# Attention-phase row-maximum staging buffers: from per-item rotating tiles to two permanent tiles zeroed once

A Trainium2 kernel in Tile, reviewed for correctness before it was run.

## The reference

~~~python
import numpy as np
import jax
import jax.numpy as jnp
def _softmax(x, axis=-1):
    return jax.nn.softmax(x, axis=axis)
def _gelu(x):
    return jax.nn.gelu(x, approximate=True)
def _silu(x):
    return jax.nn.silu(x)
def _sigmoid(x):
    return jax.nn.sigmoid(x)
def _layernorm(x, axis=-1, eps=1e-05):
    m = jnp.mean(x, axis=axis, keepdims=True)
    v = jnp.var(x, axis=axis, keepdims=True)
    return (x - m) / jnp.sqrt(v + eps)
def _scatter_add(tgt, idx, src, axis=0):
    return tgt.at[idx].add(src)
def _segment_sum(src, seg, n):
    return jax.ops.segment_sum(src, seg, n)
kernel_name = 'mk_sandwich_d1_jaxref_r4_7a4c79'
def setup_inputs(seed: int=0):
    np.random.seed(seed)
    _w = jnp.asarray
    def _L0_attn_setup():
        import jax, jax.numpy as jnp
        import numpy as np
        B, N, D = (8, 256, 256)
        H = 16
        HD = D // H
        key = jax.random.key(seed)
        ks = jax.random.split(key, 5)
        s = 0.02
        return {'x': jax.random.normal(ks[0], (B, N, D), dtype=jnp.float32), 'w_attn': jax.random.normal(ks[1], (D, 3 * D), dtype=jnp.float32) * s, 'b_attn': jnp.zeros((3 * D,), dtype=jnp.float32), 'w_proj': jax.random.normal(ks[2], (D, D), dtype=jnp.float32) * s, 'b_proj': jnp.zeros((D,), dtype=jnp.float32)}
    _L0_attn_in = _L0_attn_setup()
    def _L0_ffn_setup():
        import jax, jax.numpy as jnp
        import numpy as np
        D_IN, D_HID = (256, 1024)
        def _ternary(key, shape):
            return jax.random.randint(key, shape, -1, 2).astype(jnp.float32)
        def _tlin(x, w, s):
            return jnp.einsum('bsi,oi->bso', x, w) * s
        key = jax.random.key(seed)
        ks = jax.random.split(key, 12)
        inv = lambda fan: 1.0 / np.sqrt(fan).astype(np.float32)
        return {'x': jax.random.normal(ks[0], (4, 512, D_IN), dtype=jnp.float32), 'w1_w': _ternary(ks[1], (D_HID, D_IN)), 'w1_s': jax.random.uniform(ks[2], (D_HID,), dtype=jnp.float32) * inv(D_IN), 'w2_w': _ternary(ks[3], (D_HID, D_IN)), 'w2_s': jax.random.uniform(ks[4], (D_HID,), dtype=jnp.float32) * inv(D_IN), 'h1_w': _ternary(ks[5], (D_HID, D_HID)), 'h1_s': jax.random.uniform(ks[6], (D_HID,), dtype=jnp.float32) * inv(D_HID), 'h2_w': _ternary(ks[7], (D_HID, D_HID)), 'h2_s': jax.random.uniform(ks[8], (D_HID,), dtype=jnp.float32) * inv(D_HID), 'w3_w': _ternary(ks[9], (D_IN, D_HID)), 'w3_s': jax.random.uniform(ks[10], (D_IN,), dtype=jnp.float32) * inv(D_HID)}
    _L0_ffn_in = _L0_ffn_setup()
    _d = {'L0_attn_x': _L0_attn_in['x'], 'L0_attn_w_attn': _L0_attn_in['w_attn'], 'L0_attn_b_attn': _L0_attn_in['b_attn'], 'L0_attn_w_proj': _L0_attn_in['w_proj'], 'L0_attn_b_proj': _L0_attn_in['b_proj'], 'L0_ffn_w1_w': _L0_ffn_in['w1_w'], 'L0_ffn_w1_s': _L0_ffn_in['w1_s'], 'L0_ffn_w2_w': _L0_ffn_in['w2_w'], 'L0_ffn_w2_s': _L0_ffn_in['w2_s'], 'L0_ffn_h1_w': _L0_ffn_in['h1_w'], 'L0_ffn_h1_s': _L0_ffn_in['h1_s'], 'L0_ffn_h2_w': _L0_ffn_in['h2_w'], 'L0_ffn_h2_s': _L0_ffn_in['h2_s'], 'L0_ffn_w3_w': _L0_ffn_in['w3_w'], 'L0_ffn_w3_s': _L0_ffn_in['w3_s']}
    _x0 = _d['L0_attn_x']
    _d['L0_attn_x'] = jax.random.normal(jax.random.fold_in(jax.random.key(seed), 1), (1, 4096, 256), dtype=_x0.dtype)
    del _x0
    return _d
def reference(L0_attn_x, L0_attn_w_attn, L0_attn_b_attn, L0_attn_w_proj, L0_attn_b_proj, L0_ffn_w1_w, L0_ffn_w1_s, L0_ffn_w2_w, L0_ffn_w2_s, L0_ffn_h1_w, L0_ffn_h1_s, L0_ffn_h2_w, L0_ffn_h2_s, L0_ffn_w3_w, L0_ffn_w3_s):
    def _L0_attn_ref(x, w_attn, b_attn, w_proj, b_proj):
        import jax, jax.numpy as jnp
        import numpy as np
        B, N, D = (8, 256, 256)
        H = 16
        HD = D // H
        b, n, d = x.shape
        hd = d // H
        scale = hd ** (-0.5)
        qkv = x @ w_attn + b_attn
        q, k, v = jnp.split(qkv, 3, axis=-1)
        q = q.reshape(b, n, H, hd).transpose(0, 2, 1, 3)
        k = k.reshape(b, n, H, hd).transpose(0, 2, 1, 3)
        v = v.reshape(b, n, H, hd).transpose(0, 2, 1, 3)
        logits = jnp.einsum('bhqd,bhkd->bhqk', q, k) * scale
        causal = jnp.tril(jnp.ones((n, n), dtype=bool))
        logits = jnp.where(causal[None, None, :, :], logits, -jnp.inf)
        weights = jax.nn.softmax(logits, axis=-1)
        out = jnp.einsum('bhqk,bhkd->bhqd', weights, v)
        out = out.transpose(0, 2, 1, 3).reshape(b, n, d)
        return out @ w_proj + b_proj
    def _L0_ffn_ref(x, w1_w, w1_s, w2_w, w2_s, h1_w, h1_s, h2_w, h2_s, w3_w, w3_s):
        import jax, jax.numpy as jnp
        import numpy as np
        D_IN, D_HID = (256, 1024)
        def _ternary(key, shape):
            return jax.random.randint(key, shape, -1, 2).astype(jnp.float32)
        def _tlin(x, w, s):
            return jnp.einsum('bsi,oi->bso', x, w) * s
        h = jax.nn.silu(_tlin(x, w1_w, w1_s)) * _tlin(x, w2_w, w2_s)
        h = jax.nn.gelu(_tlin(h, h1_w, h1_s), approximate=False)
        h = jax.nn.gelu(_tlin(h, h2_w, h2_s), approximate=False)
        return _tlin(h, w3_w, w3_s)
    x = L0_attn_x
    x = x + _layernorm(_L0_attn_ref(_layernorm(x, axis=-1), L0_attn_w_attn, L0_attn_b_attn, L0_attn_w_proj, L0_attn_b_proj), axis=-1)
    x = x + _layernorm(_L0_ffn_ref(_layernorm(x, axis=-1), L0_ffn_w1_w, L0_ffn_w1_s, L0_ffn_w2_w, L0_ffn_w2_s, L0_ffn_h1_w, L0_ffn_h1_s, L0_ffn_h2_w, L0_ffn_h2_s, L0_ffn_w3_w, L0_ffn_w3_s), axis=-1)
    return x
_drawn_inputs = setup_inputs
def setup_inputs(seed=0):
    import zlib
    import numpy as np
    out = dict(_drawn_inputs(seed))
    spreads = {'L0_attn_b_attn': (0.0, 0.1), 'L0_attn_b_proj': (0.0, 0.1)}
    factors = {}
    for name, (base, spread) in spreads.items():
        noise = np.random.default_rng([zlib.crc32(name.encode()), seed]).standard_normal(out[name].shape)
        drawn = base * np.exp(spread * noise) if base else spread * noise
        out[name] = jnp.asarray(drawn.astype(out[name].dtype))
    for name, factor in factors.items():
        out[name] = (out[name] * factor).astype(out[name].dtype)
    return out
~~~

## The kernel before

This version deadlocked:

~~~text
DeadlockException: Deadlock detected!
Tile wc_w1_0_512_2501 (needed by I-2502, InstDMACopy from kernel.py::481) is waiting for a slot of tag 'wc' of pool 'wk2' (bufs=2); all of that tag's slots are held by wc_w1_0_0_1588, wc_w1_0_256_2060.
Tile x3_3237 (needed by I-3238, InstDMACopy from kernel.py::82) is waiting for a slot of tag 'x' of pool 'xpool' (bufs=2); all of that tag's slots are held by x0_2047, x2_1461.
Tile mcol_1_1_1280 (needed by I-1281, InstMemset from kernel.py::275) is waiting for a slot of tag 'mcol' of pool 'wk1' (bufs=1); all of that tag's slots are held by mcol_1_0_989.
If the tiles on a line above must be live at the same time, raise bufs= for their tag or give some of them another tag.
  line 739, in kernel: with tile.TileContext(nc) as tc:
~~~

~~~python
from collections import deque
from contextlib import ExitStack
import concourse.bass as bass
import concourse.tile as tile
from concourse import mybir
from concourse._compat import with_exitstack
from concourse.masks import make_identity
F32 = mybir.dt.float32
F32R = mybir.dt.float32r
AF = mybir.ActivationFunctionType
ALU = mybir.AluOpType
AX = mybir.AxisListType
PSUM = bass.MemoryType.PSUM
P = 128
QB = 512
NT = QB // P
NEG = -1.0e30
EPS = 1e-5
LAG = 2
LEAD = 3
class Background:
    def __init__(self):
        self.work = deque()
    def add(self, name, gen, size):
        self.work.append([name, gen, size])
    def step(self):
        while self.work:
            head = self.work[0]
            head[2] = max(head[2] - 1, 0)
            if next(head[1], False) is not False:
                return
            self.work.popleft()
    def pace(self, left):
        for _ in range(-(-sum(size for *_, size in self.work) // left)):
            self.step()
    def finish(self, name=None):
        while self.work and (name is None or any(w[0] == name for w in self.work)):
            self.step()
@with_exitstack
def sandwich_kernel(
    ctx: ExitStack,
    tc: tile.TileContext,
    x: bass.AP,
    w_attn: bass.AP,
    b_attn: bass.AP,
    w_proj: bass.AP,
    b_proj: bass.AP,
    w1: bass.AP,
    w1_s: bass.AP,
    w2: bass.AP,
    w2_s: bass.AP,
    h1: bass.AP,
    h1_s: bass.AP,
    h2: bass.AP,
    h2_s: bass.AP,
    w3: bass.AP,
    w3_s: bass.AP,
    out: bass.AP,
):
    nc = tc.nc
    S, D = x.shape
    F = w1.shape[1]
    H = 16
    HD = D // H
    HW = 32
    VW = HD + 1
    G = H // 4
    NB = S // QB
    DC = D // P
    FC = F // P
    SCALE = HD ** -0.5
    const = ctx.enter_context(tc.tile_pool(name="const", bufs=1))
    xpool = ctx.enter_context(tc.tile_pool(name="xpool", bufs=2))
    scratch = ctx.enter_context(
        tc.tile_pool(name="scratch", bufs=1, space=bass.MemoryType.DRAM)
    )
    stat = ctx.enter_context(tc.tile_pool(name="stat", bufs=3))
    def rows(src, j):
        return src[j * QB : (j + 1) * QB, :].rearrange("(t p) d -> p t d", p=P)
    def load_block(j, src=x):
        t = xpool.tile([P, NT, D], F32, tag="x", name=f"x{j}")
        nc.sync.dma_start(out=t, in_=rows(src, j))
        return t
    x1 = [
        scratch.tile([QB, D], F32, tag=f"x1_{j}", name=f"x1_{j}") for j in range(NB)
    ]
    xb = {0: load_block(0)}
    flag = ctx.enter_context(tc.tile_pool(name="flag", bufs=1)).tile(
        [1, 1], mybir.dt.int32, tag="flag", name="flag"
    )
    sources = {"w1": w1, "w2": w2, "h1": h1, "h2": h2, "w3": w3}
    rounded = {
        key: scratch.tile(list(src.shape), F32, tag=f"r_{key}", name=f"r_{key}")
        for key, src in sources.items()
    }
    ident = const.tile([P, P], F32, tag="ident", name="ident")
    make_identity(nc, ident)
    neghalf = const.tile([P, NT], F32, tag="neghalf", name="neghalf")
    nc.gpsimd.memset(neghalf, -0.5)
    def layernorm_stats(src, mv, t):
        st = stat.tile([P, nc.vector.BN_STATS_DIM], F32, tag="bn", name="bn")
        nc.vector.bn_stats(st, src)
        nc.vector.bn_aggr(mv[:, t, :], st)
    def layernorm_rstd(mv):
        ve = stat.tile([P, NT], F32, tag="ve", name="ve")
        nc.vector.tensor_scalar_add(ve, mv[:, :, 1], EPS)
        rstd = stat.tile([P, NT], F32, tag="rstd", name="rstd")
        nc.gpsimd.tensor_tensor(rstd, ve, neghalf, ALU.pow)
        return rstd
    def normalize(dst, src, mv, rstd, t, engine=nc.vector):
        engine.tensor_scalar(
            dst, src, mv[:, t, 0:1], rstd[:, t : t + 1], ALU.subtract, ALU.mult
        )
    with ExitStack() as actx:
        aw = actx.enter_context(tc.tile_pool(name="aw", bufs=1))
        kv = actx.enter_context(tc.tile_pool(name="kv", bufs=1))
        wk2 = actx.enter_context(tc.tile_pool(name="wk2", bufs=2))
        wk1 = actx.enter_context(tc.tile_pool(name="wk1", bufs=1))
        qp = actx.enter_context(tc.tile_pool(name="qp", bufs=6))
        ep = actx.enter_context(tc.tile_pool(name="ep", bufs=6))
        ps_s = actx.enter_context(tc.tile_pool(name="ps_s", bufs=2, space=PSUM))
        ps_av = actx.enter_context(tc.tile_pool(name="ps_av", bufs=1, space=PSUM))
        ps_m = actx.enter_context(tc.tile_pool(name="ps_m", bufs=3, space=PSUM))
        def bank(name):
            return ps_m.tile([P, 512], F32, tag="m", name=name)
        def two_banks(name):
            return ps_s.tile([P, 2, QB], F32, tag="s", name=name)
        wqk = aw.tile([P, DC, 2 * D], F32, tag="wqk", name="wqk")
        nc.scalar.dma_start(
            out=wqk, in_=w_attn[:, 0 : 2 * D].rearrange("(c p) f -> p c f", p=P)
        )
        wv = aw.tile([P, DC, D], F32, tag="wv", name="wv")
        nc.scalar.dma_start(
            out=wv, in_=w_attn[:, 2 * D : 3 * D].rearrange("(c p) f -> p c f", p=P)
        )
        bv = aw.tile([P, D], F32, tag="bv", name="bv")
        nc.scalar.dma_start(out=bv, in_=b_attn[2 * D : 3 * D].partition_broadcast(P))
        bqk = aw.tile([P, 2 * DC], F32, tag="bqk", name="bqk")
        nc.scalar.dma_start(out=bqk, in_=b_attn[0 : 2 * D].rearrange("(s p) -> p s", p=P))
        nc.vector.tensor_scalar(bqk[:, 0:DC], bqk[:, 0:DC], SCALE, None, ALU.mult)
        two = aw.tile([P, 1], F32, tag="two", name="two")
        nc.vector.tensor_reduce(
            two,
            ident.rearrange("p (h e) -> p h e", e=HW)[:, :, 0:2],
            AX.XY,
            ALU.add,
        )
        ones = aw.tile([P, P], F32R, tag="ones", name="ones")
        nc.vector.tensor_copy(ones, two.to_broadcast([P, P]))
        wp = aw.tile([P, DC, D], F32, tag="wp", name="wp")
        nc.scalar.dma_start(out=wp, in_=w_proj.rearrange("(c p) f -> p c f", p=P))
        bp = aw.tile([P, D], F32, tag="bp", name="bp")
        nc.scalar.dma_start(out=bp, in_=b_proj.partition_broadcast(P))
        mask = aw.tile([P, QB], F32, tag="mask", name="mask")
        nc.gpsimd.memset(mask, 0.0)
        nc.gpsimd.affine_select(
            out=mask[:, QB - P : QB],
            in_=mask[:, QB - P : QB],
            compare_op=ALU.is_ge,
            fill=NEG,
            base=0,
            pattern=[[-1, P]],
            channel_multiplier=1,
        )
        kT, vb, qT, mT = [], [], {}, {}
        halves_of = {
            (s, j): scratch.tile([2, D, QB], F32, tag=f"{s}_{j}", name=f"{s}h_{j}")
            for s in "qk"
            for j in range(NB)
        }
        def features(j, s, c):
            i = "qk".index(s)
            ps = two_banks(f"p{s}_{j}_{c}")[:, 0, :]
            for d in range(DC):
                nc.tensor.matmul(
                    ps,
                    lhsT=wqk[:, d, i * D + c * P : i * D + (c + 1) * P],
                    rhs=xTs[j][:, d, :],
                    start=(d == 0),
                    stop=(d == DC - 1),
                )
            full = wk1.tile([P, QB], F32, tag="full", name=f"full{s}_{j}_{c}")
            nc.scalar.activation(
                full,
                ps,
                AF.Identity,
                bias=bqk[:, i * DC + c : i * DC + c + 1],
                scale=1.0 if i else SCALE,
            )
            hi = wk1.tile([P, QB], F32R, tag="hi", name=f"hi{s}_{j}_{c}")
            nc.gpsimd.tensor_copy(hi, full)
            lo = wk1.tile([P, QB], F32R, tag="lo", name=f"lo{s}_{j}_{c}")
            nc.gpsimd.tensor_tensor(lo, full, hi, ALU.subtract)
            for half, part in enumerate((hi, lo)):
                nc.sync.dma_start(
                    out=halves_of[s, j][half, c * P : (c + 1) * P, :], in_=part.bitcast(F32)
                )
        def by_rows(tile_):
            return tile_.bitcast(F32).rearrange("(h s d) n -> h s d n", h=4, s=2)
        def queries(j, g):
            parts = []
            for half, tag in enumerate(("qh", "ql")):
                q = qp.tile([P, QB], F32R, tag=tag, name=f"{tag}_{j}_{g}")
                heads = halves_of["q", j][half, g * 64 : (g + 1) * 64, :].rearrange(
                    "(h d) n -> h d n", d=HD
                )
                nc.sync.dma_start(
                    out=by_rows(q), in_=heads[:, None].to_broadcast([4, 2, HD, QB])
                )
                parts.append(q)
            qT[j, g] = parts
        xTs = {}
        def prep(j):
            xj = xb[0] if j == 0 else load_block(j)
            mv = stat.tile([P, NT, 2], F32, tag="mv", name=f"mv_{j}")
            for t in range(NT):
                layernorm_stats(xj[:, t, :], mv, t)
                if t == 1:
                    yield True
            rstd = layernorm_rstd(mv)
            for t in range(NT):
                normalize(xj[:, t, :], xj[:, t, :], mv, rstd, t, nc.gpsimd)
            k_j = kv.tile([P, G, QB], F32R, tag=f"k{j}", name=f"k{j}")
            kT.append(k_j)
            v_j = kv.tile([P, NT, H * VW + HD], F32, tag=f"v{j}", name=f"v{j}")
            vb.append(v_j)
            nc.gpsimd.memset(v_j[:, :, H * VW :], 0.0)
            v_heads = v_j[:, :, 0 : H * VW].rearrange("p t (h e) -> p t h e", e=VW)
            nc.gpsimd.memset(v_heads[:, :, :, HD:VW], 1.0)
            yield True
            xT = xTs[j] = wk1.tile([P, DC, QB], F32, tag="T", name=f"xT_{j}")
            ps = two_banks(f"pt_{j}")
            for c in range(DC):
                for t in range(NT):
                    nc.tensor.transpose(
                        ps[:, c, t * P : (t + 1) * P], xj[:, t, c * P : (c + 1) * P], ident
                    )
            nc.scalar.copy(xT, ps)
            yield True
            for s in "kq":
                for c in range(DC):
                    features(j, s, c)
                    yield True
                if s == "k":
                    for g in range(G):
                        heads = halves_of["k", j][:, g * 64 : (g + 1) * 64, :].rearrange(
                            "s (h d) n -> h s d n", d=HD
                        )
                        nc.sync.dma_start(out=by_rows(k_j[:, g, :]), in_=heads)
            for g in range(2):
                queries(j, g)
            for half in range(0, NT, 2):
                ps = two_banks(f"pv_{j}_{half}")[:, 0, :].rearrange("p (t f) -> p t f", t=2)
                for t in range(2):
                    for c in range(DC):
                        nc.tensor.matmul(
                            ps[:, t, :],
                            lhsT=xT[:, c, (half + t) * P : (half + t + 1) * P],
                            rhs=wv[:, c, :],
                            start=(c == 0),
                            stop=(c == DC - 1),
                        )
                full = wk1.tile([P, 2, D], F32, tag="full", name=f"fullv_{j}_{half}")
                nc.scalar.copy(full, ps)
                for t in range(2):
                    nc.gpsimd.tensor_tensor(
                        v_heads[:, half + t, :, 0:HD],
                        full[:, t, :].rearrange("p (h d) -> p h d", d=HD),
                        bv.rearrange("p (h d) -> p h d", d=HD),
                        ALU.add,
                    )
                yield True
        def maxima(j, g):
            mcol = wk1.tile([P, NT, P], F32, tag="mcol", name=f"mcol_{j}_{g}")
            nc.gpsimd.memset(mcol, 0.0)
            neg = stat.tile([P, NT, 4], F32, tag="neg", name=f"neg_{j}_{g}")
            for t in range(NT):
                mx = stat.tile([P, 4, NB], F32, tag="mx", name=f"mx_{j}_{g}_{t}")
                for c in range(j + 1):
                    n = QB if c < j else (t + 1) * P
                    yield [(j, g, t, c, pr, n, mx, neg, mcol) for pr in (1, 0)]
        class MaxUnit:
            passes = 2
            def __init__(self, j, g, t, c, pr, n, mx, neg, mcol):
                self.at = j, g, t, c, pr
                self.n, self.mx, self.neg, self.mcol = n, mx, neg, mcol
                self.ps = {h: bank(f"pm_{j}_{g}_{t}_{c}_{h}") for h in (2 * pr, 2 * pr + 1)}
                self.diagonal = c == j
            def one_pass(self, m):
                j, g, t, c, pr = self.at
                n = self.n
                for h, ps in self.ps.items():
                    r = slice(h * HW, (h + 1) * HW)
                    nc.tensor.matmul(
                        ps[:, 0:n],
                        lhsT=qT[j, g][m][r, t * P : (t + 1) * P],
                        rhs=kT[c][r, g, 0:n],
                        start=(m == 0),
                        stop=(m == 1),
                    )
            def finish(self):
                j, g, t, c, pr = self.at
                n = self.n
                for h, ps in self.ps.items():
                    if not self.diagonal:
                        nc.vector.tensor_reduce(
                            self.mx[:, h, c : c + 1], ps[:, 0:n], AX.X, ALU.max
                        )
                        continue
                    nc.vector.tensor_tensor_reduce(
                        out=ps[:, 0:n],
                        in0=ps[:, 0:n],
                        in1=mask[:, QB - n : QB],
                        scale=1.0,
                        scalar=-3.0e38,
                        op0=ALU.add,
                        op1=ALU.max,
                        accum_out=self.mx[:, h, c : c + 1],
                    )
                if not (self.diagonal and pr == 0):
                    return False
                neg, mcol = self.neg, self.mcol
                nc.vector.tensor_reduce(
                    neg[:, t, :], self.mx[:, :, 0 : j + 1], AX.X, ALU.max, negate=True
                )
                if t < NT - 1:
                    return False
                high = stat.tile([P, NT, 4], F32R, tag="high", name=f"high_{j}_{g}")
                nc.vector.tensor_copy(high, neg)
                nc.vector.tensor_copy(mcol[:, :, 0:P:HW], high)
                nc.vector.tensor_tensor(mcol[:, :, 1:P:HW], neg, high, ALU.subtract)
                return True
            def to_rows(self):
                j, g = self.at[:2]
                ps = two_banks(f"pmt_{j}_{g}")[:, 0, :]
                for t in range(NT):
                    nc.tensor.transpose(
                        ps[:, t * P : (t + 1) * P], self.mcol[:, t, :], ident
                    )
                mrow = wk2.tile([P, QB], F32R, tag="mrow", name=f"mrow_{j}_{g}")
                nc.vector.tensor_copy(mrow, ps)
                mT[j, g] = mrow
        class ScoreUnit:
            passes = 3
            def __init__(self, j, g, kt, pr):
                self.at = j, g, kt, pr
                c, tt = divmod(kt, NT)
                self.k = kT[c][:, g, tt * P : (tt + 1) * P]
                self.diagonal = c == j
                self.q0 = tt * P if self.diagonal else 0
                self.ps = ps_s.tile([P, 2, QB], F32, tag="s", name=f"s_{j}_{g}_{kt}_{pr}")
            def one_pass(self, m):
                j, g, kt, pr = self.at
                a = ones if m == 2 else self.k
                b = mT[j, g] if m == 2 else qT[j, g][m]
                for i in range(2):
                    r = slice((2 * pr + i) * HW, (2 * pr + i + 1) * HW)
                    nc.tensor.matmul(
                        self.ps[:, i, self.q0 :],
                        lhsT=a[r, :],
                        rhs=b[r, self.q0 :],
                        start=(m == 0),
                        stop=(m == 2),
                    )
            def finish(self):
                j, g, kt, pr = self.at
                q0 = self.q0
                e = ep.tile([P, 2, QB], F32, tag="e", name=f"e_{j}_{g}_{kt}_{pr}")
                nc.scalar.activation(e[:, :, q0:], self.ps[:, :, q0:], AF.Exp)
                if self.diagonal:
                    at = e[:, :, q0 : q0 + P]
                    nc.gpsimd.affine_select(
                        out=at,
                        in_=at,
                        compare_op=ALU.is_ge,
                        fill=0.0,
                        base=0,
                        pattern=[[0, 2], [1, P]],
                        channel_multiplier=-1,
                    )
                return e
        class Values:
            def __init__(self):
                self.queue = deque()
                self.av = None
            def add(self, j, g, kt, q0, es, now):
                mid = (q0 + QB) // 2
                for half in ((q0, mid), (mid, QB)):
                    self.queue.append((now + LAG, j, g, kt, half, es))
            def step(self, now):
                if not self.queue or self.queue[0][0] > now:
                    return
                _, j, g, kt, (lo, hi), es = self.queue.popleft()
                last = NT * (j + 1) - 1
                if self.av is None:
                    self.av = ps_av.tile([P, QB], F32, tag="av", name=f"av_{j}_{g}")
                for h in range(4):
                    o = (4 * g + h) * VW
                    nc.tensor.matmul(
                        self.av[h * HW : (h + 1) * HW, lo:hi],
                        lhsT=vb[kt // NT][:, kt % NT, o : o + HW],
                        rhs=es[h // 2][:, h % 2, lo:hi],
                        start=(kt == 0 and lo == 0),
                        stop=(kt == last and hi == QB),
                    )
                if kt == last and hi == QB:
                    av_sb = wk1.tile([P, QB], F32, tag="av_sb", name=f"av_sb_{j}_{g}")
                    nc.scalar.copy(av_sb, self.av)
                    self.av = None
                    avs[j, g] = av_sb
                    bg.add(("divide", j), divide(j, g), 1)
                    if g == G - 1:
                        bg.add(("project", j), project(j), 4)
        avs, ob = {}, {}
        def divide(j, g):
            if g == 0:
                ob[j] = wk1.tile([P, NT, D], F32, tag="oy", name=f"o_{j}")
            ps = two_banks(f"pa_{j}_{g}")[:, 0, :]
            for t in range(NT):
                nc.tensor.transpose(
                    ps[:, t * P : (t + 1) * P], avs[j, g][:, t * P : (t + 1) * P], ident
                )
            pv = ps.rearrange("p (t h e) -> p t h e", t=NT, e=HW)
            rec = stat.tile([P, NT, 4, 1], F32, tag="rec", name=f"rec_{j}_{g}")
            nc.vector.reciprocal(rec, pv[:, :, :, HD : HD + 1])
            nc.vector.tensor_tensor(
                ob[j][:, :, g * 64 : (g + 1) * 64].rearrange("p t (h d) -> p t h d", d=HD),
                pv[:, :, :, 0:HD],
                rec.to_broadcast([P, NT, 4, HD]),
                ALU.mult,
            )
            yield True
        def project(j):
            xj = load_block(j)
            oT = wk1.tile([P, DC, QB], F32, tag="T", name=f"oT_{j}")
            ps = two_banks(f"po_{j}")
            for c in range(DC):
                for t in range(NT):
                    nc.tensor.transpose(
                        ps[:, c, t * P : (t + 1) * P], ob[j][:, t, c * P : (c + 1) * P], ident
                    )
            nc.scalar.copy(oT, ps)
            yield True
            y = wk1.tile([P, NT, D], F32, tag="oy", name=f"y_{j}")
            mv = stat.tile([P, NT, 2], F32, tag="mv", name=f"mvy_{j}")
            for half in range(0, NT, 2):
                ps = two_banks(f"py_{j}_{half}")[:, 0, :].rearrange("p (t f) -> p t f", t=2)
                for t in range(2):
                    for c in range(DC):
                        nc.tensor.matmul(
                            ps[:, t, :],
                            lhsT=oT[:, c, (half + t) * P : (half + t + 1) * P],
                            rhs=wp[:, c, :],
                            start=(c == 0),
                            stop=(c == DC - 1),
                        )
                nc.vector.tensor_tensor(
                    y[:, half : half + 2, :],
                    ps,
                    bp[:, None, :].to_broadcast([P, 2, D]),
                    ALU.add,
                )
                for t in range(2):
                    layernorm_stats(y[:, half + t, :], mv, half + t)
                yield True
            rstd = layernorm_rstd(mv)
            for t in range(NT):
                normalize(y[:, t, :], y[:, t, :], mv, rstd, t, nc.gpsimd)
                nc.gpsimd.tensor_tensor(y[:, t, :], y[:, t, :], xj[:, t, :], ALU.add)
            nc.sync.dma_start(out=rows(x1[j], 0), in_=y)
            yield True
        PW = 256
        fit = aw.tile([P, PW], F32, tag="fit", name="fit")
        nc.gpsimd.memset(fit, 1.0)
        def halve_weights():
            for key, src in sources.items():
                for c in range(src.shape[0] // P):
                    for o in range(0, src.shape[1], PW):
                        at = (slice(c * P, (c + 1) * P), slice(o, o + PW))
                        w = wk2.tile([P, PW], F32, tag="wc", name=f"wc_{key}_{c}_{o}")
                        nc.sync.dma_start(out=w, in_=src[at])
                        hi = wk2.tile([P, PW], F32R, tag="wh", name=f"wh_{key}_{c}_{o}")
                        nc.gpsimd.tensor_copy(hi, w)
                        nc.sync.dma_start(out=rounded[key][at], in_=hi.bitcast(F32))
                        nc.gpsimd.tensor_tensor(w, w, hi, ALU.subtract)
                        nc.gpsimd.tensor_scalar(w, w, 0.0, None, ALU.is_equal)
                        nc.gpsimd.tensor_tensor(fit, fit, w, ALU.mult)
                        yield True
        def count_low():
            col = stat.tile([P, 1], F32, tag="col", name="col")
            nc.vector.tensor_reduce(col, fit, AX.X, ALU.add)
            ps = two_banks("pcol")[:, 0, :]
            nc.tensor.transpose(ps[0:1, 0:P], col, ident)
            total = stat.tile([1, 1], F32, tag="total", name="total")
            nc.vector.tensor_reduce(total, ps[0:1, 0:P], AX.X, ALU.add)
            nc.vector.tensor_scalar(flag, total, float(P * PW), None, ALU.is_lt)
        bg = Background()
        halving = halve_weights()
        actx.enter_context(
            tc.manual_schedule(engines={mybir.EngineType.PE, mybir.EngineType.Pool})
        )
        items = [(j, g) for j in range(NB) for g in range(G)]
        count = [NT * (j + 1) for j, g in items]
        first = [sum(count[:n]) for n in range(len(items) + 1)]
        stream = (pair for item in items for pair in maxima(*item))
        rows_due = deque()
        def issue(*units):
            for m in range(3):
                for unit in units:
                    if m < unit.passes:
                        unit.one_pass(m)
            left = []
            for unit in units:
                done = unit.finish()
                if unit.passes == 3:
                    left.append(done)
                elif done:
                    rows_due.append((now + 4, unit))
            return left
        def rows_of(limit):
            while rows_due and rows_due[0][0] <= limit:
                rows_due.popleft()[1].to_rows()
        values = Values()
        issued = now = 0
        for _ in prep(0):
            pass
        for g in range(2, G):
            queries(0, g)
        while issued < first[1] + LEAD:
            for args in next(stream):
                issue(MaxUnit(*args))
            issued += 1
        rows_of(now + 4)
        for n, (j, g) in enumerate(items):
            if g == 0 and j + 1 < NB:
                bg.add(("prep", j + 1), prep(j + 1), 9)
            if g == 2 and j + 1 < NB:
                bg.finish(("prep", j + 1))
                queries(j + 1, 2)
                queries(j + 1, 3)
            begun = issued
            goal = min(first[min(n + 2, len(items))] + LEAD, first[-1])
            for kt in range(count[n]):
                due = begun + (goal - begun) * (kt + 1) // count[n] - issued
                pairs = [next(stream) for _ in range(due)]
                issued += due
                es = []
                if pairs:
                    for pr in range(2):
                        score = ScoreUnit(j, g, kt, pr)
                        es += issue(score, MaxUnit(*pairs[0][pr]))
                        values.step(now + pr)
                    for pair in pairs[1:]:
                        for args in pair:
                            issue(MaxUnit(*args))
                else:
                    es = issue(ScoreUnit(j, g, kt, 0), ScoreUnit(j, g, kt, 1))
                    values.step(now)
                    values.step(now + 1)
                now += 2
                values.add(j, g, kt, max(kt - NT * j, 0) * P, es, now - 1)
                rows_of(now)
                bg.pace(count[n] - kt + (count[n] if g == 0 else 0))
                if j > 0 and kt % 4 == 2 and kt < NT * j:
                    next(halving, None)
            rows_of(now + 2)
            if n == len(items) - 2:
                for _ in halving:
                    pass
                count_low()
        while values.queue:
            values.step(now)
            now += 1
        bg.finish()
    def load_scale(pool, src, tag):
        s = pool.tile([P, FC], F32, tag=tag, name=tag)
        nc.gpsimd.dma_start(out=s, in_=src.rearrange("(c p) -> p c", p=P))
        return s
    fs = ctx.enter_context(tc.tile_pool(name="fs", bufs=1))
    s1 = load_scale(fs, w1_s, "s1")
    s2 = load_scale(fs, w2_s, "s2")
    sh1 = load_scale(fs, h1_s, "sh1")
    sh2 = load_scale(fs, h2_s, "sh2")
    s3 = fs.tile([P, D], F32, tag="s3", name="s3")
    nc.gpsimd.dma_start(out=s3, in_=w3_s.partition_broadcast(P))
    def feed_forward(halves):
        DT = F32R if halves else F32
        parts = 2 if halves else 1
        with ExitStack() as fctx:
            fw = fctx.enter_context(tc.tile_pool(name="fw", bufs=1))
            f2 = fctx.enter_context(tc.tile_pool(name="f2", bufs=2))
            hp = fctx.enter_context(tc.tile_pool(name="hp", bufs=2 if halves else 3))
            ps_f = fctx.enter_context(tc.tile_pool(name="ps_f", bufs=6, space=PSUM))
            ps_t = fctx.enter_context(tc.tile_pool(name="ps_t", bufs=2, space=PSUM))
            def load_weights(key, eng, pieces=1):
                src = rounded[key] if halves else sources[key]
                k, n = src.shape[0] // P, src.shape[1]
                w = fw.tile([P, k, n], DT, tag=key, name=f"{key}_{parts}")
                raw = w.bitcast(F32) if halves else w
                view = src.rearrange("(c p) f -> p c f", p=P)
                step = n // pieces
                for i in range(pieces):
                    s = slice(i * step, (i + 1) * step)
                    eng.dma_start(out=raw[:, :, s], in_=view[:, :, s])
                return w
            w1_sb = load_weights("w1", nc.sync, 2)
            w2_sb = load_weights("w2", nc.scalar, 2)
            h1_sb = load_weights("h1", nc.sync, 4)
            h2_sb = load_weights("h2", nc.scalar, 4)
            w3_sb = load_weights("w3", nc.sync)
            def activations(n, name):
                if not halves:
                    return (hp.tile([P, n, QB], F32, tag=f"h{n}", name=name),)
                return tuple(
                    hp.tile([P, n, QB], F32R, tag=f"h{n}{p}", name=f"{name}{p}") for p in "hl"
                )
            def settle(dst, c, full):
                if halves:
                    hi, lo = dst
                    nc.vector.tensor_copy(hi[:, c, :], full)
                    nc.vector.tensor_tensor(lo[:, c, :], full, hi[:, c, :], ALU.subtract)
            def chunk(dst, c, name):
                if not halves:
                    return dst[0][:, c, :]
                return f2.tile([P, QB], F32, tag="full", name=name)
            def norm_block(j):
                xj = xb[j] = load_block(0, x1[j])
                mv = stat.tile([P, NT, 2], F32, tag="mv", name=f"mvf{parts}_{j}")
                for t in range(NT):
                    layernorm_stats(xj[:, t, :], mv, t)
                rstd = layernorm_rstd(mv)
                xT = activations(DC, f"xTf{parts}_{j}")
                pts = [
                    ps_t.tile([P, QB], F32, tag="t", name=f"ptf{parts}_{j}_{c}")
                    for c in range(DC)
                ]
                for t in range(NT):
                    xh = f2.tile([P, D], F32, tag="xhf", name=f"xhf{parts}_{j}_{t}")
                    normalize(xh, xj[:, t, :], mv, rstd, t)
                    for c in range(DC):
                        nc.tensor.transpose(
                            pts[c][:, t * P : (t + 1) * P], xh[:, c * P : (c + 1) * P], ident
                        )
                for c in range(DC):
                    nc.scalar.copy(xT[0][:, c, :], pts[c])
                    if halves:
                        nc.vector.tensor_tensor(
                            xT[1][:, c, :], pts[c], xT[0][:, c, :], ALU.subtract
                        )
                return xT
            def linear(w, oc, src, kc, name):
                ps = ps_f.tile([P, QB], F32, tag="f", name=name)
                for c in range(kc):
                    for i, part in enumerate(src):
                        nc.tensor.matmul(
                            ps,
                            lhsT=w[:, c, oc * P : (oc + 1) * P],
                            rhs=part[:, c, :],
                            start=(c == 0 and i == 0),
                            stop=(c == kc - 1 and i == parts - 1),
                        )
                return ps
            xT = norm_block(0)
            for j in range(NB):
                ha = activations(FC, f"ha{parts}_{j}")
                for oc in range(FC):
                    za = linear(w1_sb, oc, xT, DC, f"za{parts}_{j}_{oc}")
                    zb = linear(w2_sb, oc, xT, DC, f"zb{parts}_{j}_{oc}")
                    sl = f2.tile([P, QB], F32, tag="sl", name=f"sl{parts}_{j}_{oc}")
                    nc.scalar.activation(sl, za, AF.Silu, scale=s1[:, oc : oc + 1])
                    h = chunk(ha, oc, f"fa{parts}_{j}_{oc}")
                    nc.vector.scalar_tensor_tensor(
                        h, zb, s2[:, oc : oc + 1], sl, ALU.mult, ALU.mult
                    )
                    settle(ha, oc, h)
                src = ha
                for layer, (w, sc) in enumerate(((h1_sb, sh1), (h2_sb, sh2))):
                    if layer == 1 and j + 1 < NB:
                        xT = norm_block(j + 1)
                    hb = activations(FC, f"hb{parts}_{j}_{layer}")
                    for oc in range(FC):
                        z = linear(w, oc, src, FC, f"z{parts}_{j}_{layer}_{oc}")
                        h = chunk(hb, oc, f"fb{parts}_{j}_{layer}_{oc}")
                        nc.scalar.activation(h, z, AF.Gelu, scale=sc[:, oc : oc + 1])
                        settle(hb, oc, h)
                    src = hb
                y = f2.tile([P, NT, D], F32, tag="yf", name=f"yf{parts}_{j}")
                mv = stat.tile([P, NT, 2], F32, tag="mv", name=f"mvo{parts}_{j}")
                for t in range(NT):
                    ps = ps_f.tile([P, QB], F32, tag="f", name=f"pyf{parts}_{j}_{t}")
                    for c in range(FC):
                        for i, part in enumerate(src):
                            nc.tensor.matmul(
                                ps[:, 0:D],
                                lhsT=part[:, c, t * P : (t + 1) * P],
                                rhs=w3_sb[:, c, :],
                                start=(c == 0 and i == 0),
                                stop=(c == FC - 1 and i == parts - 1),
                            )
                    nc.vector.tensor_tensor(y[:, t, :], ps[:, 0:D], s3, ALU.mult)
                    layernorm_stats(y[:, t, :], mv, t)
                rstd = layernorm_rstd(mv)
                for t in range(NT):
                    normalize(y[:, t, :], y[:, t, :], mv, rstd, t)
                    nc.gpsimd.tensor_tensor(y[:, t, :], y[:, t, :], xb[j][:, t, :], ALU.add)
                nc.sync.dma_start(
                    out=out[j * QB : (j + 1) * QB, :].rearrange("(t p) d -> p t d", p=P),
                    in_=y,
                )
    low = nc.values_load(flag, min_val=0, max_val=1)
    with tc.If(low < 1) as either:
        feed_forward(True)
    with either.Else():
        feed_forward(False)
def kernel(**inputs):
    import numpy as np
    import concourse.bacc as bacc
    from concourse.bass_utils import run_bass_kernel_spmd
    def given(name):
        return np.asarray(inputs["L0_" + name])
    x = given("attn_x")
    arrays = {
        "x": x.reshape(x.shape[-2:]),
        "w_attn": given("attn_w_attn"),
        "b_attn": given("attn_b_attn"),
        "w_proj": given("attn_w_proj"),
        "b_proj": given("attn_b_proj"),
    }
    for n in ("w1", "w2", "h1", "h2", "w3"):
        arrays[n + "_t"] = given(f"ffn_{n}_w").T
        arrays[n + "_s"] = given(f"ffn_{n}_s")
    arrays = {f"in_{k}_dram": np.ascontiguousarray(v) for k, v in arrays.items()}
    nc = bacc.Bacc("TRN2", target_bir_lowering=False, num_devices=1)
    args = [
        nc.dram_tensor(k, v.shape, mybir.dt.from_np(v.dtype), kind="ExternalInput").ap()
        for k, v in arrays.items()
    ]
    args.append(nc.dram_tensor("out_0_dram", x.shape[-2:], F32, kind="ExternalOutput").ap())
    with tile.TileContext(nc) as tc:
        sandwich_kernel(tc, *args)
    r = run_bass_kernel_spmd(nc, [arrays], core_ids=[0])
    return r.results[0]["out_0_dram"].reshape(x.shape)
~~~

## The change

The row maxima of each (block, head group) item are staged in a mostly zero tile `mcol`, which TensorE transposes into the rows used by the score matmuls. The change replaces the per-item tile, which was cleared anew for every item, by two permanent tiles in `aw`, chosen by `g % 2` and cleared once before the manually ordered section. Each item overwrites only the same two columns per 32-wide head slot, so the zeros elsewhere survive. GpSimd then no longer has to wait in mid-stream for a staging slot.

~~~diff
--- before.py
+++ after.py
@@ -270,10 +270,9 @@
                         ALU.add,
                     )
                 yield True
         def maxima(j, g):
-            mcol = wk1.tile([P, NT, P], F32, tag="mcol", name=f"mcol_{j}_{g}")
-            nc.gpsimd.memset(mcol, 0.0)
+            mcol = mcols[g % 2]
             neg = stat.tile([P, NT, 4], F32, tag="neg", name=f"neg_{j}_{g}")
             for t in range(NT):
                 mx = stat.tile([P, 4, NB], F32, tag="mx", name=f"mx_{j}_{g}_{t}")
                 for c in range(j + 1):
@@ -468,8 +467,11 @@
                 normalize(y[:, t, :], y[:, t, :], mv, rstd, t, nc.gpsimd)
                 nc.gpsimd.tensor_tensor(y[:, t, :], y[:, t, :], xj[:, t, :], ALU.add)
             nc.sync.dma_start(out=rows(x1[j], 0), in_=y)
             yield True
+        mcols = [aw.tile([P, NT, P], F32, tag=f"mcol{i}", name=f"mcol{i}") for i in range(2)]
+        for mcol in mcols:
+            nc.gpsimd.memset(mcol, 0.0)
         PW = 256
         fit = aw.tile([P, PW], F32, tag="fit", name="fit")
         nc.gpsimd.memset(fit, 1.0)
         def halve_weights():
~~~

## The check

The check is the build for the chip, then a run in the instruction-level simulator with its race detector on. The run must end, and the outputs must be finite and agree with the reference within bounds. The ways it can end:

A. it passes
B. a data race: two accesses to the same memory (SBUF, PSUM or DRAM) that nothing orders, a PSUM bank conflict among them
C. a semaphore race: a wait that different increments can meet, or an increment or clear that is not ordered with a wait and can change what the wait sees
D. deadlock or hang: instructions wait on each other for ever, whether the build finds the cycle, the simulator stops, or the run times out
E. NaN or inf turns up in an output or on the way
F. wrong values: finite, but they differ from the reference by more than the check allows
G. a read of memory that was never written or still holds another tile's data, or an access out of bounds
H. the build refuses the kernel: no space, an operand or instruction that the hardware rules do not allow, or a check of the builder such as low-precision accumulation
I. the chip stops the program with an error

## The review, before the run

**The changed buffers.** VectorE writes `mcol[:, :, 0:P:HW]` and `mcol[:, :, 1:P:HW]`; TensorE reads the tile in `to_rows`. The column set is the same for every item, so a single memset is enough. `mcols` is bound before the first `next(stream)`.

Parity alternates across blocks as well, since G = 4. At most two maxima steps are issued per `kt`, so item m+2 finishes at least four iterations after item m. `to_rows` follows its finish by about two iterations. Each overwrite is therefore traced after the transposes that read the old data, and Tile orders the two. The cycle in the old report is gone: no `mcol` memset is left in the ordered Pool stream.

**Space.** The attention phase needs about 200 KiB per partition (`kv` 100, `qp` 24, `ep` 24, `aw` 17.6, `wk1` 16, the rest small). The Trainium skill's SBUF page gives about 208 KiB usable. PSUM is 4 + 1 + 3 = 8 banks.

**Other slots under fixed PE and Pool order.** A slot wait is harmless if every access to the displaced tile is traced before the new first write.
- `full`, `hi`, `lo`, `T`, `oy`: `Background` is a FIFO that runs one generator at a time, so their lifetimes do not overlap.
- `qp`: exactly six live query pairs.
- `ep`: at most six live tiles, since half 1 of step i is consumed in step i+2.
- `ps_s`: two; `ps_m`: three for a two-bank unit.

**`av_sb` (bufs=1) with `av` (bufs=1).** `Values.step` copies `av` into `av_sb`; only `divide` frees `av_sb`, and `divide` waits in the FIFO behind `prep`. With LAG = 2, an item's last half is consumed at `kt`=1, `pr`=0 of the next item. The next item's first `av` matmul follows at `kt`=1, `pr`=1, before that iteration's `bg.pace`. So `divide` of item n−1 must be traced by the end of `kt`=0 of item n+1.

Block 0 meets this: `divide(0,0)` runs at (0,1) `kt`=3, and the next ones run at once.

Block 1:
- Item (1,0), count 8: `prep(2)` (size 9) is queued first. `divide(0,3)` and `project(0)` join at `kt`=1.
- `left` goes 16, 15, …, 9 while the total size goes 9, 13, 12, …, 7. That is one step per `kt`, eight in all.
- Item (1,1) `kt`=0: the total is 6 and `left` is 8, so one step, the ninth and last yield of `prep(2)`.
- Item (1,1) `kt`=1, `pr`=0: `nc.scalar.copy(av_sb, self.av)` for (1,0) is traced. `pr`=1: the first matmul into `av_1_1`. Only the pace after that runs `divide(0,3)`.

The old message confirms the count. `x0_2047` is the load in `project(0)`. Tile, DMA, `oT`, `po`, eight transposes and a copy occupy ids 2047–2059, and `wc_w1_0_256` is 2060, the halving at (1,1) `kt`=2. So `project(0)` starts at `kt`=2, and `divide(0,3)` ran one step earlier, at `kt`=1.

The cycle is then:
- the `av_1_1` matmul waits for the slot of `av_1_0`;
- that slot waits for the ScalarE copy into `av_sb_1_0`;
- the copy waits for the slot of `av_sb_0_3`;
- that slot waits for the `divide(0,3)` transposes, which stand later in the fixed PE order.

The old build stopped before reaching this point, so its report could not show it. Later blocks with a `prep` queued in front escape: count 12 or more gives at least ten steps within g = 0.

**Numerics.** The mask, the max subtraction through the `high`/low split, and the zeroed tail of `v_j` look sound.

The place that deserves least trust is `av_sb` in `wk1` against the pace of `prep(2)`.

A 4%, B 1%, C 1%, D 89%, E 1%, F 2%, G 1%, H 1%, I 0%.
Forecast: D

## The result

The version deadlocked.

~~~text
DeadlockException: Deadlock detected!
Tile x1_3804 (needed by I-3805, InstDMACopy from kernel.py::82) is waiting for a slot of tag 'x' of pool 'xpool' (bufs=2); all of that tag's slots are held by x0_2037, x3_3221.
Tile av_sb_1_0_1962 (needed by I-1963, InstTensorCopy from kernel.py::407) is waiting for a slot of tag 'av_sb' of pool 'wk1' (bufs=1); all of that tag's slots are held by av_sb_0_3_1484.
Tile av_1_1_1981 (needed by I-1982, InstMatmult from kernel.py::398) is waiting for a slot of tag 'av' of pool 'ps_av' (bufs=1); all of that tag's slots are held by av_1_0_1503.
Tile qh_2_3_2345 (needed by I-2346, InstDMACopy from kernel.py::207) is waiting for a slot of tag 'qh' of pool 'qp' (bufs=6); all of that tag's slots are held by qh_1_1_804, qh_1_2_927, qh_1_3_931, qh_2_0_1871, qh_2_1_1875, qh_2_2_2341.
Tile ql_2_3_2347 (needed by I-2348, InstDMACopy from kernel.py::207) is waiting for a slot of tag 'ql' of pool 'qp' (bufs=6); all of that tag's slots are held by ql_1_1_806, ql_1_2_929, ql_1_3_933, ql_2_0_1873, ql_2_1_1877, ql_2_2_2343.
Tile wc_w1_1_0_3347 (needed by I-3348, InstDMACopy from kernel.py::483) is waiting for a slot of tag 'wc' of pool 'wk2' (bufs=2); all of that tag's slots are held by wc_w1_0_512_2489, wc_w1_0_768_2887.
If the tiles on a line above must be live at the same time, raise bufs= for their tag or give some of them another tag.
  line 741, in kernel: with tile.TileContext(nc) as tc:
~~~

## The repair

A later version passed the same check. Against the failing version:

~~~diff
--- before.py
+++ after.py
@@ -21,8 +21,8 @@
 class Background:
     def __init__(self):
         self.work = deque()
-    def add(self, name, gen, size):
-        self.work.append([name, gen, size])
+    def add(self, name, gen, size, first=False):
+        self.work.insert(0 if first else len(self.work), [name, gen, size])
     def step(self):
         while self.work:
             head = self.work[0]
@@ -164,8 +164,8 @@
         )
         kT, vb, qT, mT = [], [], {}, {}
         halves_of = {
-            (s, j): scratch.tile([2, D, QB], F32, tag=f"{s}_{j}", name=f"{s}h_{j}")
-            for s in "qk"
+            (s, j): scratch.tile([H, 2, HD, QB], F32, tag=f"{s}_{j}", name=f"{s}_{j}")
+            for s in ("k", "qh", "ql")
             for j in range(NB)
         }
         def features(j, s, c):
@@ -192,21 +192,21 @@
             lo = wk1.tile([P, QB], F32R, tag="lo", name=f"lo{s}_{j}_{c}")
             nc.gpsimd.tensor_tensor(lo, full, hi, ALU.subtract)
             for half, part in enumerate((hi, lo)):
-                nc.sync.dma_start(
-                    out=halves_of[s, j][half, c * P : (c + 1) * P, :], in_=part.bitcast(F32)
-                )
-        def by_rows(tile_):
-            return tile_.bitcast(F32).rearrange("(h s d) n -> h s d n", h=4, s=2)
+                places = [("k", half)] if i else [(("qh", "ql")[half], d) for d in range(2)]
+                for key, d in places:
+                    nc.sync.dma_start(
+                        out=halves_of[key, j][8 * c : 8 * (c + 1), d], in_=part.bitcast(F32)
+                    )
+        def load_rows(dst, key, j, g):
+            nc.sync.dma_start(
+                out=dst.bitcast(F32),
+                in_=halves_of[key, j][4 * g : 4 * (g + 1)].rearrange("h s d n -> (h s d) n"),
+            )
         def queries(j, g):
             parts = []
-            for half, tag in enumerate(("qh", "ql")):
+            for tag in ("qh", "ql"):
                 q = qp.tile([P, QB], F32R, tag=tag, name=f"{tag}_{j}_{g}")
-                heads = halves_of["q", j][half, g * 64 : (g + 1) * 64, :].rearrange(
-                    "(h d) n -> h d n", d=HD
-                )
-                nc.sync.dma_start(
-                    out=by_rows(q), in_=heads[:, None].to_broadcast([4, 2, HD, QB])
-                )
+                load_rows(q, tag, j, g)
                 parts.append(q)
             qT[j, g] = parts
         xTs = {}
@@ -243,10 +243,7 @@
                     yield True
                 if s == "k":
                     for g in range(G):
-                        heads = halves_of["k", j][:, g * 64 : (g + 1) * 64, :].rearrange(
-                            "s (h d) n -> h s d n", d=HD
-                        )
-                        nc.sync.dma_start(out=by_rows(k_j[:, g, :]), in_=heads)
+                        load_rows(k_j[:, g, :], "k", j, g)
             for g in range(2):
                 queries(j, g)
             for half in range(0, NT, 2):
@@ -407,7 +404,7 @@
                     nc.scalar.copy(av_sb, self.av)
                     self.av = None
                     avs[j, g] = av_sb
-                    bg.add(("divide", j), divide(j, g), 1)
+                    bg.add(("divide", j), divide(j, g), 1, first=True)
                     if g == G - 1:
                         bg.add(("project", j), project(j), 4)
         avs, ob = {}, {}
@@ -534,8 +531,6 @@
             issued += 1
         rows_of(now + 4)
         for n, (j, g) in enumerate(items):
-            if g == 0 and j + 1 < NB:
-                bg.add(("prep", j + 1), prep(j + 1), 9)
             if g == 2 and j + 1 < NB:
                 bg.finish(("prep", j + 1))
                 queries(j + 1, 2)
@@ -543,6 +538,8 @@
             begun = issued
             goal = min(first[min(n + 2, len(items))] + LEAD, first[-1])
             for kt in range(count[n]):
+                if (g, kt) == (0, 2) and j + 1 < NB:
+                    bg.add(("prep", j + 1), prep(j + 1), 9)
                 due = begun + (goal - begun) * (kt + 1) // count[n] - issued
                 pairs = [next(stream) for _ in range(due)]
                 issued += due
~~~

## Which parts matter

Each of these was run through the same check:

- only the part of the repair at lines 24 to 25 (from `def add(self, name, gen, size):`) of the failing version: deadlocked, as before
- only the part of the repair at lines 167 to 168 (from `(s, j): scratch.tile([2, D, QB], F32, tag=f"{s}_{j}", name=f"{s}h_{j}"`) of the failing version: was refused by the build ("IndexError: slice (Some(0), Some(128), None) for dimension 1 is out of range [0, 2] for [16, 2, 16, 512] /   line 742, in kernel: sandwich_kernel(tc, *args) /   line 527, in sandwich_kernel: for _ in prep(0):")
- only the part of the repair at lines 537 to 546 (from `if g == 0 and j + 1 < NB:`) of the failing version: was refused by the build ("ValueError: Unable to balance aps with more than 3 dims for APs k0_186 and kh_0_149 with shapes [4, 32, 1, 512] and [4, 2, 16, 512]; aps [[65536, 4], [2048, 32], [1, 1], [1, 512]] and [[8192, 4], [131072, 2], [512, 16], [1, 512]] /   Generated at kernel.py:249 /   line 741, in kernel: with tile.TileContext(nc) as tc:")
- the repair without its part at lines 167 to 168 (from `(s, j): scratch.tile([2, D, QB], F32, tag=f"{s}_{j}", name=f"{s}h_{j}"`) of the failing version: was refused by the build ("IndexError: slice (Some(0), Some(8), None) for dimension 0 is out of range [0, 2] for [2, 256, 512] /   line 739, in kernel: sandwich_kernel(tc, *args) /   line 524, in sandwich_kernel: for _ in prep(0):")
- the repair without its part at lines 410 to 410 (from `bg.add(("divide", j), divide(j, g), 1)`) of the failing version: passed the check
- the repair without its part at lines 537 to 546 (from `if g == 0 and j + 1 < NB:`) of the failing version: deadlocked, as before

## Why

**The fault.** A divide step is placed in the TensorE order behind a matmul that cannot start until that divide has run. `manual_schedule` fixes the order of TensorE and GpSimd. `av` (pool `ps_av`) and `av_sb` (pool `wk1`) have one slot each. `bg.add(("divide", j), divide(j, g), 1)` appends the divide behind whatever `prep` is already queued.

**Code order.** With LAG = 2, the last half of an item is consumed at `kt`=1, `pr`=0 of the next item. The next item's first `av` matmul follows at `kt`=1, `pr`=1, and `bg.pace` comes after both.

1. Item (1,0), `kt`=0: `prep(2)`, size 9, is the only work left in the queue; the spent `divide(0,2)` in front of it is popped by the first step.
2. Item (1,0), `kt`=1: `av_sb_0_3` is written. `divide(0,3)` and `project(0)` queue behind `prep(2)`.
3. `left` runs from 16 to 9 and the total never exceeds it, so each of the eight trips takes one step. All eight go to `prep(2)`.
4. Item (1,1), `kt`=0: total 6, left 8, one step. This is the ninth and last yield of `prep(2)`.
5. Item (1,1), `kt`=1: I-1963 copies `av_1_0` into `av_sb_1_0`. Then I-1982, the first matmul into `av_1_1`, is traced. Only the pace after it traces the `divide(0,3)` transposes.

**The cycle.** I-1982 waits for the slot of `av_1_0`. That slot is freed by I-1963. I-1963 waits for the slot of `av_sb_0_3`. That slot is freed by the `divide(0,3)` transposes, which stand after I-1982 on TensorE.

These are the `av_1_1` and `av_sb_1_0` lines of the message. The `x`, `qh`, `ql` and `wc` lines name later instructions, and by code order they are consequences. The changed `mcol` lines take no part. The `mcol` waiter of the old report has gone, and the next cycle showed itself.

**What removes it.** The part at lines 537 to 546 decides. It adds `prep(j + 1)` at `(g, kt) == (0, 2)`, after the divide and project of the previous block. By the same count, `divide(0,3)` is then traced at item (1,0), `kt`=1, one item earlier. Without this part the rest of the repair still deadlocked. With it but without line 410 the kernel passed. It is a real cure, because the order changes, but it rests on the pace arithmetic.

Putting the divide first (lines 24 to 25 and 410) is neither needed nor enough. The run without line 410 leaves `first` unused and passes.

**Why `first=True` alone fails.** The message of that run is not shown. The code suggests the tag `oy`: `divide(1,0)` would overtake `project(0)`. Then `o_1` is written before `y_0` in the single slot, and is held until `project(1)`, which is queued behind `project(0)`.

**A second fault lay behind the deadlock.** With only lines 537 to 546 the build refused with "Unable to balance aps with more than 3 dims" for `k0_186`, at kernel.py:249. That is the DMA into `by_rows(k_j[:, g, :])`, which the failing version already has. The parts that re-lay `halves_of` and load with `load_rows` remove it. The two IndexErrors come from mixing old and new layouts, so they say nothing about either fault.

**Smallest repair supported.** Lines 537 to 546 plus the layout parts. The run without line 410 is this, apart from the inert `first` argument.

**Not settled.** Whether the build would also refuse the query DMA in its old layout, and whether later blocks would have met the `av_sb` cycle.

## On a chip

The build stops, so no program reaches a chip. If the same order and waits were issued, TensorE should hang at the matmul into `av_1_1`: the Trainium skill's TensorE page has MATMULs start in program order, and its page on debugging hangs lists an unsatisfiable set of waits as a cause (not run). The refused DMA is a separate matter. In the error its SBUF side steps one whole partition in the second dimension (`[2048, 32]`, where a row of `k0` is 4 × 512 = 2048 elements), and `by_rows(q)` has the same form. The skill's DMA page says that such a later step, unless walked through a DGE shape register, puts the data in the wrong SBUF bytes on trn2 (not run here).

## The review in hindsight

The forecast and the cause were right. The deciding step was to count paces against the single `av_sb` slot: "`divide` of item n−1 must be traced by the end of `kt`=0 of item n+1". The numbers for block 1 then put `divide(0,3)` one pace too late. The tool names the same two pairs, `av_sb_1_0` behind `av_sb_0_3` and `av_1_1` behind `av_1_0`. Checking the count against the tile ids of the old report was a sound way to test it without a run.

One real gap remains. The review does not look at the DMA shapes, and gave H 1%. The run of lines 537 to 546 alone shows the build refusing the `k0` load. `heads` is rearranged to "h s d n", which gives four dimensions, against the destination `[4, 32, 1, 512]` in the error. Those lines are in plain view, though no limit on dimensions is stated before the error message. It did not come first, so the letter stands.

## What to carry to other kernels

When a fix removes one cycle from a hand-ordered kernel, count every other single-slot tag again: the old report can stop before the next cycle, and a deadlock can also hide a later build error. For each such tag, find where the step that frees the slot is traced, and compare it with the instruction on the fixed-order engine that needs the slot. Where a paced queue places the freeing step, work the pace out for every block with real numbers: here the shortest block met the bound and the next one did not. Moving one task to the front of the queue was not enough here; when the long task was queued decided it.
